# A change to a kernel

A Trainium2 kernel in Tile. Each change is traced through the code before it is run; then its result is given, and at the end why.

## The inputs

From the reference program:

~~~python
kernel_name = 'mk_conv_attn_hybrid_d2_conv_nchw128_f0ea8f'
~~~

The reference program's inputs, by name, type and shape:

~~~text
x: float32 [4, 128, 64, 64]
L0_conv_w_off: float32 [18, 128, 3, 3]
L0_conv_b_off: float32 [18]
L0_conv_w_mask: float32 [9, 128, 3, 3]
L0_conv_b_mask: float32 [9]
L0_conv_weight: float32 [128, 128, 3, 3]
L0_conv_bias: float32 [128]
L1_attn_rx_theta: float32 [8]
L1_attn_ry_theta: float32 [8]
L1_attn_w_comb: float32 [128, 128]
L1_attn_b_comb: float32 [128]
L1_attn_w1: float32 [512, 8]
L1_attn_b1: float32 [512]
L1_attn_w2: float32 [128, 512]
L1_attn_b2: float32 [128]
L1_attn_g1: float32 [128]
L1_attn_beta1: float32 [128]
L1_attn_g2: float32 [128]
L1_attn_beta2: float32 [128]
L1_ffn_router_w: float32 [128, 8]
L1_ffn_router_b: float32 [8]
L1_ffn_expert_w: float32 [8, 128, 128]
L1_ffn_expert_b: float32 [8, 128]
~~~

## The kernel

This version passes the check below. Parts that the changes do not touch are left out, as marked.

~~~python
import math
from contextlib import ExitStack
import concourse.bass as bass
import concourse.tile as tile
from concourse import mybir
from concourse.masks import make_identity
from concourse._compat import with_exitstack
F32 = mybir.dt.float32
I32 = mybir.dt.int32
F32R = mybir.dt.float32r
AF = mybir.ActivationFunctionType
ALU = mybir.AluOpType
AX = mybir.AxisListType
PE = mybir.EngineType.PE
DVE = mybir.EngineType.DVE
PSUM = bass.MemoryType.PSUM
DRAM = bass.MemoryType.DRAM
P = 128
C = 128
HH = 64
WW = 64
NPOS = HH * WW
NBLK = NPOS // P
CH = 512
NCH = NPOS // CH
KK = 9
HEADS = 16
HD = 8
NGRP = 4
FFN = 512
NE = 8
TW = WW + 3
LO = -2.0
HI = HH + 0.5
ROUND = 12582912.0
LAG = 2
SHARE = ((0, 2, 4, 6), (0, 1, 2, 3, 4, 5, 6)) * 2
NKT = 8
NP2 = 8
NV = 4
NF2 = 13
QW = 12
QG = 4 * QW
QR = HEADS * QW + 24
PI2_A = 6.28125
PI2_B = 2.0 * math.pi - PI2_A
SIN = (-0.1666666596354223, 0.00833324210801853, -0.00019822735835019672, 2.6347445557912756e-06)
class Beside:
    STEP = 1.82
    RATE = 0.44
    LATE = 0.50
    def __init__(self):
        self.now = self.credit = self.dve = self.pool = self.bank = 0.0
        self.lock = None
        self.rate = self.RATE
        self.queue = []
    def add(self, name, gen, rank, first=False):
        job = dict(name=name, gen=gen, rank=rank, late=not first, ready=self.now, need=None)
        if self._next(job):
            self.queue.append(job)
            self._sort()
    def _sort(self):
        self.queue.sort(key=lambda j: (j["rank"], j["late"]))
    def _next(self, job):
        job["need"] = next(job["gen"], None)
        return job["need"] is not None
    def _run(self, job):
        pe, dve, lat, hold, _ = job["need"]
        end = self.now
        if pe:
            end = self.now + 0.45 + pe
            self.credit -= pe
        if dve:
            self.dve = max(self.dve, end + (0.2 if pe else 0.0)) + dve
            end = self.dve
        if pe and hold is not None:
            self.bank = end
            self.lock = job if hold else None
        job["ready"] = end + lat if lat >= 0.0 and (pe or lat) else self.now
        self.floor = 0.0
        if not self._next(job):
            self.queue.remove(job)
        job["ready"] = max(job["ready"], self.floor)
    def _fits(self, job, backlog):
        pe, dve, lat, hold, after = job["need"]
        if max(job["ready"], after) > self.now + 0.3:
            return False
        if (dve or not pe) and self.dve - self.now > backlog:
            return False
        return not pe or hold is None or not (
            self.lock not in (None, job) or (self.lock is None and self.bank > self.now + 0.4)
        )
    def step(self, backlog):
        self.now += self.STEP
        self.credit = min(self.credit + self.rate, self.RATE)
        for fills, limit in ((False, min(0.8, backlog)), (True, backlog), (False, backlog)):
            for _ in range(1 if fills else 8):
                job = next(
                    (j for j in self.queue
                     if (j["need"][0] > 0) == fills and self._fits(j, limit)), None
                )
                if job is None or (fills and self.credit - job["need"][0] < -self.LATE):
                    break
                self._run(job)
    def rank(self, name, rank):
        for j in self.queue:
            if j["name"] == name:
                j["rank"] = rank
        self._sort()
    def has(self, name):
        return any(j["name"] == name for j in self.queue)
    def force(self, name):
        job = next(j for j in self.queue if j["name"] == name)
        if self.lock not in (None, job):
            job = self.lock
        pe, dve, lat, hold, after = job["need"]
        self.now = max(self.now, job["ready"], after, self.dve - 2.0, self.bank if pe else 0.0)
        self.credit = 0.0
        self._run(job)
    def gathered(self):
        self.pool = max(self.pool, self.now + 1.0) + 5.2
        return self.pool + 6.0
    def powered(self):
        self.pool = max(self.pool, self.dve + 0.2) + 1.1
        self.floor = self.pool + 0.3
    def drain(self, name=None):
        while True:
            left = [j for j in self.queue if name is None or j["name"] == name]
            if not left:
                return
            job = left[0] if left[0]["need"][3] is None else self.lock or left[0]
            self._run(job)
FREE = -1.0
def need(pe=0.0, dve=0.0, lat=0.0, hold=False, after=0.0):
    return pe, dve, lat, hold, after
def ve(n, ops=1):
    return ops * (0.17 + n / 960.0)
MM256 = 0.44
MM128 = 0.23
def tr(n):
    return 0.13 + 0.115 * n
# ... lines 142 to 164 left out
):
    nc = tc.nc
    NB = x.shape[0]
    xf = x.rearrange("b c h w -> b c (h w)")
    of = out.rearrange("b c h w -> b c (h w)")
    cpool = ctx.enter_context(tc.tile_pool(name="const", bufs=1))
    big = ctx.enter_context(tc.tile_pool(name="big", bufs=1))
    work = ctx.enter_context(tc.tile_pool(name="work", bufs=2))
    dram = ctx.enter_context(tc.tile_pool(name="table", bufs=1, space=DRAM))
    ps_s = ctx.enter_context(tc.tile_pool(name="ps_s", bufs=3, space=PSUM))
    ps_a = ctx.enter_context(tc.tile_pool(name="ps_a", bufs=1, space=PSUM))
    ps_m = ctx.enter_context(tc.tile_pool(name="ps_m", bufs=1, space=PSUM))
    beside = Beside()
    prepared = {}
    progress = {}
    featuring = []
    alone = []
    def misc(name):
        if alone:
            return ps_s.tile([P, 2, 512], F32, tag="sc", name=name)[:, 0, :]
        return ps_m.tile([P, 512], F32, tag="misc", name=name)
    def by_columns(dst, lhsT, rhs, start, stop):
        for c in range(0, P, 32):
            nc.tensor.matmul(
                dst[c : c + 32], lhsT=lhsT[:, c : c + 32], rhs=rhs, start=start, stop=stop
            )
    ident = cpool.tile([P, P], F32, name="ident")
    make_identity(nc, ident)
    expo = cpool.tile([P, 4], F32, name="expo")
    nc.vector.memset(expo, -0.5)
    def load(ap, shape, name):
        t = cpool.tile(shape, F32, name=name)
        nc.scalar.dma_start(out=t, in_=ap)
        return t
    def load_bc(ap, n, name):
        t = cpool.tile([P, n], F32, name=name)
        nc.scalar.dma_start(out=t, in_=ap.to_broadcast([P, n]))
        return t
    gm = load(gmean, [P, P], "gm")
    wom_sb = cpool.tile([P, KK, 32], F32, name="wom_sb")
    nc.vector.memset(wom_sb, 0.0)
    nc.scalar.dma_start(out=wom_sb[:, :, :27], in_=wom)
    bom_sb = cpool.tile([P, 1], F32, name="bom_sb")
# ... lines 208 to 214 left out
    ry_sb = load_bc(ry, HD, "ry_sb")
# ... lines 216 to 218 left out
    vec_sb = cpool.tile([P, 6, C], F32, name="vec_sb")
# ... lines 220 to 222 left out
    rw_sb = cpool.tile([P, 32], F32, name="rw_sb")
# ... lines 224 to 228 left out
    w1_4 = work.tile([32, FFN], F32, tag="f2", name="w1_4", bufs=NF2)
    for i in range(4):
        nc.scalar.dma_start(out=w1_4[HD * i : HD * (i + 1), :], in_=w1)
    is_lo = cpool.tile([32, 1], F32, name="is_lo")
    is_hi = cpool.tile([32, 1], F32, name="is_hi")
    pick = ident[:32, :32].rearrange("p (r l d) -> p l r d", l=2, d=HD)
    nc.vector.tensor_reduce(is_hi, pick[:, 0], AX.XY, ALU.add)
    nc.vector.tensor_reduce(is_lo, pick[:, 1], AX.XY, ALU.add)
    w1_h = work.tile([32, FFN], F32R, tag="f2", name="w1_h", bufs=NF2)
    w1_x = cpool.tile([32, FFN], F32R, name="w1_x")
    nc.vector.tensor_copy(w1_h, w1_4)
    nc.vector.tensor_tensor(w1_4, w1_4, w1_h.bitcast(F32), ALU.subtract)
    nc.vector.tensor_scalar(w1_h, w1_h.bitcast(F32), is_hi, None, ALU.mult)
    nc.vector.scalar_tensor_tensor(w1_x, w1_4, is_lo, w1_h.bitcast(F32), ALU.mult, ALU.add)
    down = cpool.tile([P, NE], F32, name="down")
    for e in range(NE):
        nc.vector.memset(down[:, e : e + 1], float(NE - e))
    def cosine(dst, a, n, r, cost):
        nc.vector.tensor_scalar(n, a, 1.0 / (2.0 * math.pi), ROUND, ALU.mult, ALU.add)
        nc.vector.tensor_scalar(n, n, ROUND, None, ALU.subtract)
        yield need(dve=2 * cost)
        for part in (PI2_A, PI2_B):
            nc.vector.scalar_tensor_tensor(a, n, -part, a, ALU.mult, ALU.add)
        yield need(dve=3 * cost)
        nc.vector.tensor_scalar(n, a, -1.0, -math.pi / 2.0, ALU.mult, ALU.add)
        nc.vector.scalar_tensor_tensor(a, a, -math.pi / 2.0, n, ALU.add, ALU.max)
        yield need(dve=2 * cost)
        nc.vector.tensor_tensor(n, a, a, ALU.mult)
        nc.vector.tensor_scalar(r, n, -SIN[-1], None, ALU.mult)
        yield need(dve=(len(SIN) - 1) * cost)
        for c in SIN[-2::-1]:
            nc.vector.scalar_tensor_tensor(r, r, -c, n, ALU.add, ALU.mult)
        yield need(dve=cost)
        nc.vector.scalar_tensor_tensor(dst, r, -1.0, a, ALU.add, ALU.mult)
    def rsqrt(dst, var, eps, n, tag):
        t = work.tile([P, n], F32, tag=tag, name=tag)
        nc.vector.tensor_scalar(t, var, eps, None, ALU.add)
        nc.gpsimd.tensor_tensor(dst, t, expo[:, :n], ALU.pow)
        beside.powered()
    cry = cpool.tile([P, HD], F32, name="cry")
    cry_n = cpool.tile([P, HD], F32, name="cry_n")
    cry_r = cpool.tile([P, HD], F32, name="cry_r")
    for _ in cosine(cry, ry_sb, cry_n, cry_r, 0.0):
        pass
    NFX = 2
    fxs = []
    for i in range(NFX):
        t = big.tile([P, 4, QR], F32, name=f"fx{i}")
        nc.gpsimd.memset(t, 0.0)
        h = t[:, :, : HEADS * QW].rearrange("p j (h d) -> p j h d", d=QW)
        nc.gpsimd.memset(h[:, :, :, HD : HD + 1], 1.0)
        fxs.append((t, h))
    NTAB = 2
    tabs = []
    zero = work.tile([P, 3, 4 * C], F32, tag="v", name="zero", bufs=NV)[:TW, :2]
    nc.vector.memset(zero, 0.0)
    for i in range(NTAB):
        t = dram.tile([TW * TW, 4 * C], F32, name=f"tab{i}")
        tv = t.rearrange("(y x) c -> y x c", x=TW)
        for s in (0, TW - 2):
            nc.sync.dma_start(out=tv[s : s + 2].rearrange("y x c -> x y c"), in_=zero)
            nc.sync.dma_start(out=tv[2 : TW - 2, s : s + 2, :], in_=zero[: TW - 4])
        tabs.append(t)
    def parked(shape, name, n=2):
        return [
            [dram.tile(shape, F32, name=f"{name}{i}_{c}") for c in range(NCH)] for i in range(n)
        ]
    x2d = parked([P, 4, C], "x2d", NB)
    fqd = parked([NGRP, P, 4, QG + 24], "fqd")
    kTd = parked([P * NGRP, CH], "kTd")
    qTd = parked([P * NGRP, CH], "qTd")
    xtd = parked([P, 4, C], "xtd", NB)
    rdd = parked([HEADS, HD, CH // HD], "rdd", NB)
    atd = parked([NGRP, P, CH], "atd", NB)
    etd = [
        [[dram.tile([P, 4, 4 * P], F32, name=f"etd{g}_{i}_{kt}") for kt in range(4)] for i in range(2)]
        for g in range(NGRP)
    ]
    def group_norm(b, xc, got):
        st = work.tile([P, 8, 6], F32, tag="gn_st", name=f"gn_st{b}")
        for i in range(8):
            yield need(dve=ve(512))
            nc.vector.bn_stats(st[:, i, :], xc[:, 512 * i : 512 * (i + 1)])
        yield need(dve=0.3, lat=0.3)
        mv = work.tile([P, 2], F32, tag="gn_mv", name=f"gn_mv{b}")
        nc.vector.bn_aggr(mv, st)
        yield need(pe=0.31, dve=0.4, lat=0.3)
        pm = misc(f"gn_pm{b}")
        nc.tensor.matmul(pm[:, 0:1], lhsT=gm, rhs=mv[:, 0:1], start=True, stop=True)
        mg = work.tile([P, 1], F32, tag="gn_mg", name=f"gn_mg{b}")
        nc.vector.tensor_copy(mg, pm[:, 0:1])
        d = work.tile([P, 1], F32, tag="gn_d", name=f"gn_d{b}")
        nc.vector.tensor_tensor(d, mv[:, 0:1], mg, ALU.subtract)
        nc.vector.scalar_tensor_tensor(d, d, d, mv[:, 1:2], ALU.mult, ALU.add)
        yield need(pe=0.31, dve=0.2, lat=0.2)
        pv = misc(f"gn_pv{b}")
        nc.tensor.matmul(pv[:, 0:1], lhsT=gm, rhs=d, start=True, stop=True)
        rs = work.tile([P, 1], F32, tag="gn_rs", name=f"gn_rs{b}")
        rsqrt(rs, pv[:, 0:1], 1e-5, 1, "gn_t")
        got.extend((mg, rs))
    def corner_table(b, xc, mg, rs, tab):
        tv = tab.rearrange("(y x) (k c) -> y x k c", x=TW, c=C)
        for ch in range(NBLK // 8):
# ... lines 332 to 334 left out
            tok = work.tile([P, 3, 4 * C], F32, tag="v", name=f"tok{b}_{ch}", bufs=NV)
            tok = tok.rearrange("p k (q c) -> p (k q) c", c=C)[:, :8]
            for i in range(0, 8, 4):
# ... lines 338 to 344 left out
                nc.vector.tensor_copy(
                    tok[:, i : i + 4, :], pt.rearrange("p (i c) -> p i c", c=C)
                )
            for par in range(2):
                for k in range(4):
                    y0 = 16 * ch + par + 2 - k // 2
                    x0 = 2 - k % 2
                    nc.sync.dma_start(
                        out=tv[y0 : y0 + 15 : 2, x0 : x0 + WW, k, :].rearrange("y x c -> x y c"),
                        in_=tok[WW * par : WW * (par + 1)],
                    )
    def offsets(b, xn, idx, wt):
        xn3 = xn.rearrange("p (h w) -> p h w", w=WW)
        HB = NBLK // 2
        for half in range(2):
            blk = slice(HB * half, HB * (half + 1))
            def temp(name, n):
                return work.tile([P, HB, n], F32, tag="p2", name=f"{name}{b}_{half}", bufs=NP2)
# ... lines 363 to 380 left out
            oc = work.tile([P, 512], F32, tag="p2", name=f"oc{b}_{half}", bufs=NP2)
# ... lines 382 to 408 left out
            def of_axis(t, a):
                return t.rearrange("p j (k a) -> p j k a", a=2)[:, :, :, a]
# ... lines 411 to 425 left out
    def deform(b, tab, idx, wt):
        AHEAD = NV - 1
        units = [(j, kg) for j in range(NBLK) for kg in range(3)]
        def gather(j, kg):
            v = work.tile([P, 3, 4 * C], F32, tag="v", name=f"v{b}_{j}_{kg}", bufs=NV)
            for k in range(3):
                kk = 3 * kg + k
                nc.gpsimd.indirect_dma_start(
                    out=v[:, k, :], out_offset=None, in_=tab,
                    in_offset=bass.IndirectOffsetOnAxis(ap=idx[:, j, kk : kk + 1], axis=0),
                )
            return v, beside.gathered()
        def weigh(v, landed, j, kg):
            v4 = v.rearrange("p k (q c) -> p (k q) c", c=C)
            w12 = wt[:, j, 3 * kg : 3 * kg + 3, :].rearrange("p k q -> p (k q)")
            yield need(dve=ve(1536), after=landed)
            nc.vector.tensor_tensor(v4, v4, w12[:, :, None].to_broadcast([P, 12, C]), ALU.mult)
            yield need(dve=ve(768) + ve(384))
            nc.vector.tensor_tensor(v[:, :, : 2 * C], v[:, :, : 2 * C], v[:, :, 2 * C :], ALU.add)
            nc.vector.tensor_tensor(v[:, :, :C], v[:, :, :C], v[:, :, C : 2 * C], ALU.add)
        ahead = [gather(*units[n]) for n in range(AHEAD)]
        yield from weigh(*ahead[0], *units[0])
        for n, (j, kg) in enumerate(units):
# ... lines 449 to 455 left out
            if i == 0 and kg == 0:
                sT = big.tile([P, KK, CH], F32, tag="xs", name=f"sT{b}_{ch}")
                xr = work.tile([P, CH], F32, tag="p2", name=f"xr{b}_{ch}", bufs=NP2)
# ... lines 459 to 485 left out
                nc.tensor.transpose(pt[:, P * k : P * (k + 1)], xr[:, P * k : P * (k + 1)], ident)
            x2 = work.tile([P, 4, C], F32, tag="p2", name=f"x2_{b}_{ch}", bufs=NP2)
            nc.vector.tensor_copy(x2, pt.rearrange("p (i c) -> p i c", c=C))
            nc.sync.dma_start(out=x2d[b][ch], in_=x2)
            mean = work.tile([P, 4], F32, tag="lt_m", name=f"mean{b}_{ch}")
            rstd = work.tile([P, 4], F32, tag="lt_r", name=f"rstd{b}_{ch}")
            if b == 0:
                yield from features(b, ch, x2, mean, rstd)
            else:
                featuring.append(True)
                beside.add("prepare", features(b, ch, x2, mean, rstd), 0.5, True)
    def layer_norm_stats(src, mean, rstd, tag):
        mv = work.tile([P, 4, 2], F32, tag=f"{tag}_mv", name=f"{tag}_mv")
        for i in range(4):
            if i % 2 == 0:
                yield need(dve=2 * (ve(128) + 0.15))
            st = work.tile([P, 6], F32, tag=f"{tag}_st", name=f"{tag}_st", bufs=4)
            nc.vector.bn_stats(st, src[:, i, :])
            nc.vector.bn_aggr(mv[:, i, :], st)
        yield need(dve=0.2, lat=0.2)
        nc.vector.tensor_copy(mean, mv[:, :, 0])
        rsqrt(rstd, mv[:, :, 1], 1e-5, 4, f"{tag}_t")
    def normalized(dst, src, mean, rstd):
        for i in range(4):
            nc.vector.tensor_scalar(
                dst[:, i, :], src[:, i, :], mean[:, i : i + 1], rstd[:, i : i + 1],
                ALU.subtract, ALU.mult,
            )
    def features(b, ch, x2, mean, rstd):
        yield from layer_norm_stats(x2, mean, rstd, "lt")
        def temp(name, shape=(P, 4 * C), dt=F32):
            return work.tile(list(shape), dt, tag="p2", name=f"{name}{b}_{ch}", bufs=NP2)
        fx, f4 = fxs[ch % NFX]
        xt, a, n, r = temp("xt"), temp("ra"), temp("rn"), temp("rr")
        yield need(dve=ve(128, 4))
        normalized(xt.rearrange("p (i c) -> p i c", c=C), x2, mean, rstd)
        nc.sync.dma_start(out=xtd[b][ch].rearrange("p i c -> p (i c)"), in_=xt)
        yield need(dve=ve(512, 2))
        a8 = a.rearrange("p (h d) -> p h d", d=HD)
        x8 = xt.rearrange("p (h d) -> p h d", d=HD)
        nc.vector.tensor_tensor(a8, x8, rx_sb[:, None, :].to_broadcast([P, 64, HD]), ALU.add)
        yield from cosine(a, a, n, r, ve(512))
        c8 = a.rearrange("p (j h d) -> p j h d", j=4, d=HD)
        q8 = n.rearrange("p (j h d) -> p j h d", j=4, d=HD)
        yield need(dve=ve(64, 7))
# ... lines 531 to 533 left out
        yield need(dve=ve(64, 7), lat=0.2)
        nc.vector.tensor_tensor(q8[:, :, :, 1], c8[:, :, :, 0], c8[:, :, :, 1], ALU.mult)
        for d in range(2, HD):
            nc.vector.tensor_tensor(q8[:, :, :, d], q8[:, :, :, d - 1], c8[:, :, :, d], ALU.mult)
        nc.gpsimd.tensor_copy(f4[:, :, :, :HD], q8)
        for g in range(NGRP):
            nc.sync.dma_start(out=fqd[b % 2][ch][g], in_=fx[:, :, QG * g : QG * (g + 1) + 24])
        yield need(pe=tr(4), dve=ve(512, 2))
        pt = misc(f"fT_ps{b}_{ch}")
        for i in range(4):
            nc.tensor.transpose(pt[:, P * i : P * (i + 1)], n[:, P * i : P * (i + 1)], ident)
        hi, lo = temp("hiT"), temp("loT")
        nc.vector.tensor_copy(hi.bitcast(F32R), pt)
        nc.vector.tensor_tensor(lo.bitcast(F32R), pt, hi, ALU.subtract)
        for part, fT in enumerate((hi, lo)):
            kd = kTd[b % 2][ch].rearrange("(h l r d) n -> l r h d n", l=2, r=2, d=HD)
            qd = qTd[b % 2][ch].rearrange("(h r l d) n -> l r h d n", l=2, r=2, d=HD)
            for rep in range(2):
                nc.sync.dma_start(out=kd[part, rep], in_=fT)
                nc.sync.dma_start(out=qd[part, rep], in_=fT)
        prepared[b, ch] = beside.dve + 7.0
        featuring.clear()
    def prepare(b):
        xs = big.tile([P, KK, CH], F32, tag="xs", name=f"xc{b}")
        xc = xs.rearrange("p k n -> p (k n)")[:, :NPOS]
        for i in range(4):
            nc.sync.dma_start(
                out=xc[:, 1024 * i : 1024 * (i + 1)], in_=xf[b, :, 1024 * i : 1024 * (i + 1)]
            )
        tab = tabs[b % NTAB]
        yield need(lat=8.0)
        got = []
        yield from group_norm(b, xc, got)
        yield from corner_table(b, xc, *got, tab)
        idx = work.tile([P, NBLK, KK], I32, tag="idx", name=f"idx{b}", bufs=1)
        wt = work.tile([P, NBLK, KK, 4], F32, tag="wt", name=f"wt{b}", bufs=1)
        yield from offsets(b, xc, idx, wt)
        yield from deform(b, tab, idx, wt)
    def bc4(v):
        return v[:, None, :].to_broadcast([P, 4, C])
    def temp2(name, shape=(P, 4, C)):
        return work.tile(list(shape), F32, tag="f2", name=name, bufs=NF2)
    def transposed(src, tag, got):
        yield need(pe=tr(4), dve=ve(512), lat=0.2)
        pt = misc(f"{tag}_ps")
        for i in range(4):
            nc.tensor.transpose(pt[:, P * i : P * (i + 1)], src[:, i, :], ident)
        t = temp2(f"{tag}T", (P, 512))
        nc.vector.tensor_copy(t, pt)
        got.append(t)
    def attention_out(b, ch, r, aT, a4):
        yield need(dve=ve(512))
        nc.vector.tensor_tensor(r, r, bc4(b_comb), ALU.add)
        yield need(dve=ve(512), lat=0.2)
        nc.vector.tensor_tensor(aT, aT, a4.rearrange("p i c -> p (i c)"), ALU.mult)
        for i in range(4):
            if i % 2 == 0:
                yield need(pe=2 * MM128, dve=ve(512) if i else 0.0, lat=0.0 if i else FREE, hold=not i)
            if i == 0:
                po = misc(f"ao_ps{b}_{ch}")
            by_columns(
                po[:, C * i : C * (i + 1)], aT[:, P * i : P * (i + 1)], wcomb_sb, True, True
            )
        nc.vector.tensor_tensor(r, r, po.rearrange("p (i c) -> p i c", c=C), ALU.add)
        m = work.tile([P, 4], F32, tag="ln_m", name=f"m1{b}_{ch}")
        rs = work.tile([P, 4], F32, tag="ln_r", name=f"r1{b}_{ch}")
        yield from layer_norm_stats(r, m, rs, "ln")
        yield need(dve=ve(128, 4))
        normalized(a4, r, m, rs)
        yield need(dve=ve(512, 2), lat=0.2)
        nc.vector.tensor_tensor(a4, a4, bc4(g1), ALU.mult)
        nc.vector.tensor_tensor(a4, a4, bc4(beta1), ALU.add)
    def feed_forward(b, ch, x4, a4):
        z3 = [
            work.tile([P, 4, HD], F32, tag=f"zf{k}", name=f"zf{k}{b}_{ch}") for k in range(3)
        ]
        zf = z3[0]
        yield need(dve=3 * ve(32))
        nc.vector.tensor_copy(zf, a4[:, :, :HD])
        yield from cosine(zf, *z3, ve(32))
        zx = work.tile([P, 4, 4, HD], F32, tag="zx", name=f"zx{b}_{ch}")
        yield need(dve=ve(32, 4), lat=0.2)
        nc.vector.tensor_tensor(zf, zf, cry[:, None, :].to_broadcast([P, 4, HD]), ALU.mult)
        nc.vector.tensor_copy(zx[:, :, 0, :].bitcast(F32R), zf)
        nc.vector.tensor_tensor(zx[:, :, 2, :].bitcast(F32R), zf, zx[:, :, 0, :], ALU.subtract)
        nc.vector.tensor_copy(zx[:, :, 1::2, :], zx[:, :, 0::2, :])
        yield need(pe=tr(4), dve=ve(512), lat=0.2)
        pz = misc(f"z_ps{b}_{ch}")
        for i in range(4):
            nc.tensor.transpose(
                pz[:32, P * i : P * (i + 1)], zx[:, i].rearrange("p l d -> p (l d)"), ident
            )
        zT = work.tile([32, 512], F32R, tag="f2", name=f"zT{b}_{ch}", bufs=NF2)
        nc.vector.tensor_copy(zT, pz[:32, :])
        hT = []
        for f in range(FFN // P):
            yield need(pe=0.43, dve=ve(512), lat=FREE if f < 3 else 0.2)
            ph = misc(f"h_ps{b}_{ch}_{f}")
            nc.tensor.matmul(ph, lhsT=w1_x[:, P * f : P * (f + 1)], rhs=zT, start=True, stop=True)
            h = temp2(f"h{b}_{ch}_{f}", (P, 512))
            nc.vector.tensor_scalar(h, ph, b1_sb[:, f : f + 1], 0.0, ALU.add, ALU.max)
            hT.append(h)
        yield need(dve=ve(512))
        nc.vector.tensor_tensor(a4, a4, bc4(b2), ALU.add)
        for i in range(4):
            for f in range(FFN // P):
                if f % 2 == 0:
                    last = i == 3 and f == 2
                    yield need(pe=2 * MM128, dve=ve(512) if last else 0.0, lat=0.0 if last else FREE, hold=not last)
                if i == 0 and f == 0:
                    pf = misc(f"f_ps{b}_{ch}")
                by_columns(
                    pf[:, C * i : C * (i + 1)], hT[f][:, P * i : P * (i + 1)], w2_sb[:, f, :],
                    f == 0, f == FFN // P - 1,
                )
        nc.vector.tensor_tensor(a4, a4, pf.rearrange("p (i c) -> p i c", c=C), ALU.add)
        m = work.tile([P, 4], F32, tag="ln_m", name=f"m2{b}_{ch}")
        rs = work.tile([P, 4], F32, tag="ln_r", name=f"r2{b}_{ch}")
        yield from layer_norm_stats(a4, m, rs, "ln")
        yield need(dve=ve(128, 4))
        normalized(a4, a4, m, rs)
        yield need(dve=ve(512, 2))
        nc.vector.tensor_tensor(a4, a4, bc4(g2), ALU.mult)
        nc.vector.tensor_tensor(a4, a4, bc4(beta2), ALU.add)
        yield need(dve=ve(512))
        nc.vector.tensor_tensor(x4, x4, a4, ALU.add)
    def experts(b, ch, x4):
        m = work.tile([P, 4], F32, tag="ln_m", name=f"m3{b}_{ch}")
        rs = work.tile([P, 4], F32, tag="ln_r", name=f"r3{b}_{ch}")
        yield from layer_norm_stats(x4, m, rs, "ln")
        yield need(dve=ve(128, 4), lat=0.2)
        u = temp2(f"u{b}_{ch}")
        normalized(u, x4, m, rs)
        got = []
        yield from transposed(u, f"u{b}_{ch}", got)
        uT = got.pop()
        def small(name, n=NE):
            return work.tile([P, 4, n] if n > 1 else [P, 4], F32, tag=name, name=f"{name}{b}_{ch}")
        def bcx(t):
            return t[:, :, None].to_broadcast([P, 4, NE])
# ... lines 674 to 676 left out
        yield need(pe=MM128, dve=ve(128), lat=0.2)
# ... lines 678 to 683 left out
        lT = work.tile([P, P], F32, tag="lT", name=f"lT{b}_{ch}")
        nc.vector.tensor_copy(lT, pl[:, :P])
        yield need(pe=tr(1), dve=ve(32, 3), lat=2.0)
# ... lines 687 to 708 left out
        yield need(dve=ve(32, 3), lat=0.2)
# ... lines 710 to 712 left out
        yield need(pe=tr(4), dve=ve(512), lat=0.2)
# ... lines 714 to 728 left out
        for i in range(4):
# ... lines 730 to 750 left out
            nc.vector.tensor_tensor(x4[:, i, :], x4[:, i, :], w[:, 0, :], ALU.add)
        got = []
        yield from transposed(x4, f"y{b}_{ch}", got)
        nc.sync.dma_start(out=of[b, :, CH * ch : CH * (ch + 1)], in_=got.pop())
    def finish(b, ch):
        x4 = temp2(f"x4_{b}_{ch}")
        nc.sync.dma_start(out=x4, in_=x2d[b][ch])
        rows = atd[b][ch].rearrange("g (h d) n -> (g h) d n", d=32)
        aT = temp2(f"aT{b}_{ch}", (P, CH))
        nc.sync.dma_start(out=aT, in_=rows[:, :HD])
        rd = work.tile([P, CH // HD], F32, tag="rd", name=f"rd{b}_{ch}")
        nc.sync.dma_start(out=rd, in_=rows[:, HD].rearrange("h (q n) -> h q n", q=HD))
        r = temp2(f"r{b}_{ch}")
        nc.sync.dma_start(out=r, in_=xtd[b][ch])
        yield need(lat=4.0)
        yield need(dve=0.6)
        nc.vector.reciprocal(rd, rd)
        nc.sync.dma_start(out=rdd[b][ch].rearrange("h q n -> (h q) n"), in_=rd)
        a4 = temp2(f"a4_{b}_{ch}")
        nc.sync.dma_start(
            out=a4.rearrange("p i c -> p (i c)"),
            in_=rdd[b][ch].rearrange("h q n -> h (q n)")[:, None, :].to_broadcast([HEADS, HD, CH]),
        )
        yield need(lat=6.0)
        yield from attention_out(b, ch, r, aT, a4)
        yield from feed_forward(b, ch, x4, a4)
        yield from experts(b, ch, x4)
    def park_context(b, g, sc, cu):
        nc.sync.dma_start(out=atd[b][sc][g], in_=cu)
        groups[b, sc] = groups.get((b, sc), 0) + 1
        if groups[b, sc] == NGRP:
            done.append((b, sc))
            if len(active) < 2:
                beside.add("finish", finishing(), 1 + len(active))
    def turn(es, run, t):
        b, g, sc = runs[run][:3]
        c, kt = divmod(t, 4)
        st = work.tile([P, 4, 4, P], F32, tag="st", name=f"st{run}_{t}", bufs=1)
        beside.dve = max(beside.dve, beside.now + 0.9)
        for pr in range(2):
            nc.vector.transpose(
                out=st[:, :, 2 * pr : 2 * pr + 2, :].rearrange("p o h (q j) -> p o (h q) j", j=32),
                in_=es[pr].rearrange("p h (q o i) -> p o (h q) i", o=4, i=32),
            )
            beside.dve += ve(1024)
        turned = etd[g][sc % 2][kt].rearrange("(o i) r x -> r i o x", i=32)
        for r in range(4):
            nc.sync.dma_start(
                out=turned[r], in_=st[32 * r : 32 * (r + 1)].rearrange("p o h x -> p o (h x)")
            )
    def fetch(run, kt):
        e = work.tile([P, 4, 4, P], F32, tag="et", name=f"et{run}_{kt}", bufs=2)
        nc.sync.dma_start(
            out=e.rearrange("p r h x -> p (r h x)"),
            in_=etd[runs[run][1]][takes[run] % 2][kt].rearrange("p r x -> p (r x)"),
        )
        fetched[run, kt] = e, beside.now + 9.0
    def from_turned(run, acc):
        b, g, sc = runs[run][:3]
        qf = keys[b, g, takes[run]][1]
        for kt in range(4):
            e, landed = fetched.pop((run, kt))
            for half in range(2):
                yield need(pe=MM256, hold=None, after=landed)
                for t in (2 * half, 2 * half + 1):
                    for h in range(4):
                        nc.tensor.matmul(
                            acc[32 * h : 32 * (h + 1), P * kt : P * (kt + 1)],
                            lhsT=qf[:, t, QW * h : QW * h + 32],
                            rhs=e[:, :, h, 32 * t : 32 * (t + 1)],
                            start=False, stop=False,
                        )
            if kt + 2 < 4:
                fetch(run, kt + 2)
    keys, queries = {}, {}
    fetched = {}
    groups, done, active = {}, [], []
    def finishing():
        active.append(True)
        while done:
            yield from finish(*done.pop(0))
        active.pop()
    def load_keys(b, g, c):
        k = work.tile([P, CH], F32R, tag="kT", name=f"kT{b}_{g}_{c}", bufs=NKT)
        nc.sync.dma_start(out=k.bitcast(F32), in_=kTd[b % 2][c][P * g : P * (g + 1)])
        q = work.tile([P, 4, QG + 24], F32, tag="qf", name=f"qf{b}_{g}_{c}", bufs=NKT)
        nc.sync.dma_start(out=q, in_=fqd[b % 2][c][g])
        keys[b, g, c] = (k, q)
    def load_queries(run):
        b, g, sc = runs[run][:3]
        if run not in queries and (b, sc) in prepared:
            q = work.tile([P, CH], F32R, tag="qT", name=f"qT{run}", bufs=3)
            nc.sync.dma_start(out=q.bitcast(F32), in_=qTd[b % 2][sc][P * g : P * (g + 1)])
            queries[run] = q
    def scores(run, t):
        b, g = runs[run][:2]
        ps = [
            ps_s.tile([P, 2, 512], F32, tag="sc", name=f"sc{run}_{t}_{pr}") for pr in range(2)
        ]
        kT, qT = keys[b, g, t // 4][0], queries[run]
        for i in range(4):
            h = 32 * i
            nc.tensor.matmul(
                ps[i // 2][:, i % 2, :],
                lhsT=kT[h : h + 32, P * (t % 4) : P * (t % 4 + 1)],
                rhs=qT[h : h + 32, :],
                start=True, stop=True,
            )
        es = []
        for pr in range(2):
            e = work.tile([P, 2, 512], F32, tag="e", name=f"e{run}_{t}_{pr}", bufs=6)
            nc.scalar.activation(e, ps[pr], AF.Exp, scale=1.0 / math.sqrt(HD))
            es.append(e)
        return es
    def context(acc, run, t, es):
        b, g, _, ts, _ = runs[run]
        qf = keys[b, g, t // 4][1]
        for h in range(4):
            nc.tensor.matmul(
                acc[32 * h : 32 * (h + 1), :],
                lhsT=qf[:, t % 4, QW * h : QW * h + 32],
                rhs=es[h // 2][:, h % 2, :],
                start=(t == ts[0]), stop=(t == ts[-1]),
            )
    WHOLE, FIRST, MORE, LAST = range(4)
    every = range(NBLK)
    runs = []
    gives, takes = set(), {}
    for c in range(NCH):
        last = c == NCH - 1
        for sc in range(c):
# ... lines 882 to 890 left out
        for g, sc in order:
# ... lines 892 to 903 left out
    ends = [0]
    for r in runs:
        ends.append(ends[-1] + len(r[3]))
    of_batch = {runs[i][0]: ends[i + 1] for i in range(len(runs))}
    parts = {}
    alone.append(True)
    beside.add("prepare", prepare(0), 2)
    while (0, 0) not in prepared:
        beside.force("prepare")
    alone.clear()
    def at_hand(step):
        run, t = steps[step]
        b, g, sc = runs[run][:3]
        if (b, g) == (0, 0):
            for c in (sc, t // 4):
                if prepared.get((b, c), beside.now + 1.0) > beside.now:
                    return False
                if (b, g, c) not in keys:
                    load_keys(b, g, c)
        load_queries(run)
        return True
    def left(run, c):
        ts = runs[run][3]
        used = [i for i, t in enumerate(ts) if t // 4 == c]
        return used[-1] if used else len(ts) - 6
    es = []
    moved = [0] * len(runs)
    n = issued = begun = 0
    beside.rate = 1.0
    with tc.manual_schedule(engines={PE, DVE}):
        while n < len(steps):
            if issued < len(steps) and issued <= n + LAG and at_hand(issued):
                es.append(scores(*steps[issued]))
                issued += 1
            elif issued <= n:
                if beside.has("prepare"):
                    beside.force("prepare")
                else:
                    beside.now += beside.STEP
                continue
            run, t = steps[n]
            b, g, sc, ts, kind = runs[run]
            following = runs[run + 1] if run + 1 < len(runs) else None
            at = n - ends[run]
            streaming = (b, g) == (0, 0)
# ... lines 949 to 962 left out
            if t == ts[0]:
                acc = ps_a.tile([P, 512], F32, tag="acc", name=f"acc{run}")
# ... lines 965 to 968 left out
            if following:
                if following[0] != b and at == 0:
                    beside.drain("prepare")
                if at == min(4, len(ts) - 1):
                    load_queries(run + 1)
                while following[:2] != (b, g) and moved[run] < NCH and left(run, moved[run]) <= at:
                    load_keys(*following[:2], moved[run])
                    moved[run] += 1
                if run + 1 in takes and at == len(ts) - 5:
                    fetch(run + 1, 0)
                    fetch(run + 1, 1)
# ... lines 980 to 993 left out
            else:
                cu = work.tile([P, 512], F32, tag="cu", name=f"cu{run}")
                if kind == LAST:
                    nc.vector.tensor_tensor(cu, parts.pop(sc), acc, ALU.add)
                else:
                    nc.vector.tensor_copy(cu, acc)
                park_context(b, g, sc, cu)
    alone.append(True)
    beside.drain()
def host_layout(i):
    import numpy as np
    def a(name):
        return np.asarray(i[name])
    def taps(w):
        return w.transpose(1, 2, 3, 0).reshape(C, KK, -1)
    def row(name):
        return a(name).reshape(1, -1)
    pos = np.arange(NPOS)
    tap = np.arange(KK)
    gy = (pos // WW - 1)[:, None] + (tap // 3)[None, :]
    gx = (pos % WW - 1)[:, None] + (tap % 3)[None, :]
    grid = np.stack([gy, gx], -1).reshape(NBLK, P, 18).transpose(1, 0, 2).astype(np.float32)
    ch = np.arange(C)
    gmean = (0.25 * (ch[:, None] // 4 == ch[None, :] // 4)).astype(np.float32)
    v = {
        "x": a("x"),
        "wom": np.concatenate([taps(a("L0_conv_w_off")), taps(a("L0_conv_w_mask"))], axis=2),
        "bom": np.concatenate([row("L0_conv_b_off"), row("L0_conv_b_mask")], axis=1).T,
        "wconv": taps(a("L0_conv_weight")),
        "bconv": row("L0_conv_bias"),
        "rx": row("L1_attn_rx_theta"),
        "ry": row("L1_attn_ry_theta"),
        "wcomb": a("L1_attn_w_comb").T,
        "w1": a("L1_attn_w1").T,
        "b1": a("L1_attn_b1").reshape(FFN // P, P).T,
        "w2": a("L1_attn_w2").T.reshape(FFN // P, P, C).transpose(1, 0, 2),
        "vecs": np.concatenate(
            [
                row("L1_attn_b_comb"), row("L1_attn_g1"), row("L1_attn_beta1"),
                row("L1_attn_b2"), row("L1_attn_g2"), row("L1_attn_beta2"),
            ],
            axis=0,
        ),
        "rw": a("L1_ffn_router_w"),
        "rb": row("L1_ffn_router_b"),
        "ew": a("L1_ffn_expert_w").transpose(1, 0, 2),
        "eb": a("L1_ffn_expert_b"),
        "grid": grid,
        "gmean": gmean,
    }
    return {k: np.ascontiguousarray(t) for k, t in v.items()}
def kernel(**inputs):
# ... lines 1046 to 1051 left out
    for name, t in host_layout(inputs).items():
        arrays[f"in_{name}_dram"] = t
        args.append(
            nc.dram_tensor(
# ... lines 1056 to 1059 left out
    args.append(nc.dram_tensor("out_0_dram", shape, F32, kind="ExternalOutput").ap())
# ... lines 1061 to 1065 left out
~~~

## The check

Each version is built for the chip and then run in the instruction-level simulator with its race detector on. The run must end, and the outputs must be finite and agree with the reference within bounds. A version can fail by a data race, a semaphore race, a deadlock, NaN or inf, wrong values, a read of memory that it has not written, or a refusal by the build. The simulator fills memory that was never written with NaN and refuses most reads of bytes that still belong to an earlier tile. Tile gives a tile its slot at its first write; tiles of one tag take their slots in the order in which the code first writes them, while other ready work may be reordered; a deadlock over slots is found when the kernel is built. The race detector takes semaphore waits and drains, with what follows from them, as order. Queue order serves between TensorE's matmuls and transposes, except in the row-tile case below; on another engine it does not order a compute instruction's write after an earlier compute instruction's read, whatever the distance. It also counts as data races, when nothing orders them, two engines on one PSUM bank and 32-partition quadrant, reads included; two matmuls from different row tiles of one tiling mode into one bank and quadrant; and two Pool instructions in which different Q7 cores both read or both write the same 16 partitions, the cores being counted from each operand's start partition. A wait on an engine's compute instruction covers its earlier compute instructions. Most reads of SBUF or PSUM bytes last written under another tensor's name are refused, padding included.

## Change 1, to the kernel above

~~~diff
--- before.py
+++ after.py
@@ -13,6 +13,8 @@
 AX = mybir.AxisListType
 PE = mybir.EngineType.PE
 DVE = mybir.EngineType.DVE
+SP = mybir.EngineType.SP
+POOL = mybir.EngineType.Pool
 PSUM = bass.MemoryType.PSUM
 DRAM = bass.MemoryType.DRAM
 P = 128
@@ -54,6 +56,16 @@
         self.lock = None
         self.rate = self.RATE
         self.queue = []
+        self.deferred = []
+    def later(self, when, emit):
+        self.deferred.append((when, emit))
+    def flush(self, until=None):
+        while self.deferred:
+            due = min(self.deferred, key=lambda d: d[0])
+            if until is not None and due[0] > until:
+                return
+            self.deferred.remove(due)
+            due[1]()
     def add(self, name, gen, rank, first=False):
         job = dict(name=name, gen=gen, rank=rank, late=not first, ready=self.now, need=None)
         if self._next(job):
@@ -92,6 +104,7 @@
         )
     def step(self, backlog):
         self.now += self.STEP
+        self.flush(self.now)
         self.credit = min(self.credit + self.rate, self.RATE)
         for fills, limit in ((False, min(0.8, backlog)), (True, backlog), (False, backlog)):
             for _ in range(1 if fills else 8):
@@ -116,6 +129,7 @@
         pe, dve, lat, hold, after = job["need"]
         self.now = max(self.now, job["ready"], after, self.dve - 2.0, self.bank if pe else 0.0)
         self.credit = 0.0
+        self.flush(self.now)
         self._run(job)
     def gathered(self):
         self.pool = max(self.pool, self.now + 1.0) + 5.2
@@ -125,6 +139,7 @@
         self.floor = self.pool + 0.3
     def drain(self, name=None):
         while True:
+            self.flush()
             left = [j for j in self.queue if name is None or j["name"] == name]
             if not left:
                 return
@@ -232,14 +247,8 @@
     is_lo = cpool.tile([32, 1], F32, name="is_lo")
     is_hi = cpool.tile([32, 1], F32, name="is_hi")
     pick = ident[:32, :32].rearrange("p (r l d) -> p l r d", l=2, d=HD)
-    nc.vector.tensor_reduce(is_hi, pick[:, 0], AX.XY, ALU.add)
-    nc.vector.tensor_reduce(is_lo, pick[:, 1], AX.XY, ALU.add)
     w1_h = work.tile([32, FFN], F32R, tag="f2", name="w1_h", bufs=NF2)
     w1_x = cpool.tile([32, FFN], F32R, name="w1_x")
-    nc.vector.tensor_copy(w1_h, w1_4)
-    nc.vector.tensor_tensor(w1_4, w1_4, w1_h.bitcast(F32), ALU.subtract)
-    nc.vector.tensor_scalar(w1_h, w1_h.bitcast(F32), is_hi, None, ALU.mult)
-    nc.vector.scalar_tensor_tensor(w1_x, w1_4, is_lo, w1_h.bitcast(F32), ALU.mult, ALU.add)
     down = cpool.tile([P, NE], F32, name="down")
     for e in range(NE):
         nc.vector.memset(down[:, e : e + 1], float(NE - e))
@@ -263,13 +272,22 @@
     def rsqrt(dst, var, eps, n, tag):
         t = work.tile([P, n], F32, tag=tag, name=tag)
         nc.vector.tensor_scalar(t, var, eps, None, ALU.add)
-        nc.gpsimd.tensor_tensor(dst, t, expo[:, :n], ALU.pow)
+        beside.later(
+            beside.dve, lambda: nc.gpsimd.tensor_tensor(dst, t, expo[:, :n], ALU.pow)
+        )
         beside.powered()
     cry = cpool.tile([P, HD], F32, name="cry")
     cry_n = cpool.tile([P, HD], F32, name="cry_n")
     cry_r = cpool.tile([P, HD], F32, name="cry_r")
-    for _ in cosine(cry, ry_sb, cry_n, cry_r, 0.0):
-        pass
+    def settle():
+        nc.vector.tensor_reduce(is_hi, pick[:, 0], AX.XY, ALU.add)
+        nc.vector.tensor_reduce(is_lo, pick[:, 1], AX.XY, ALU.add)
+        nc.vector.tensor_copy(w1_h, w1_4)
+        nc.vector.tensor_tensor(w1_4, w1_4, w1_h.bitcast(F32), ALU.subtract)
+        nc.vector.tensor_scalar(w1_h, w1_h.bitcast(F32), is_hi, None, ALU.mult)
+        nc.vector.scalar_tensor_tensor(w1_x, w1_4, is_lo, w1_h.bitcast(F32), ALU.mult, ALU.add)
+        for _ in cosine(cry, ry_sb, cry_n, cry_r, 0.0):
+            pass
     NFX = 2
     fxs = []
     for i in range(NFX):
@@ -279,16 +297,14 @@
         nc.gpsimd.memset(h[:, :, :, HD : HD + 1], 1.0)
         fxs.append((t, h))
     NTAB = 2
-    tabs = []
+    tabs = [dram.tile([TW * TW, 4 * C], F32, name=f"tab{i}") for i in range(NTAB)]
     zero = work.tile([P, 3, 4 * C], F32, tag="v", name="zero", bufs=NV)[:TW, :2]
-    nc.vector.memset(zero, 0.0)
-    for i in range(NTAB):
-        t = dram.tile([TW * TW, 4 * C], F32, name=f"tab{i}")
-        tv = t.rearrange("(y x) c -> y x c", x=TW)
+    nc.gpsimd.memset(zero, 0.0)
+    def borders(tab):
+        tv = tab.rearrange("(y x) c -> y x c", x=TW)
         for s in (0, TW - 2):
             nc.sync.dma_start(out=tv[s : s + 2].rearrange("y x c -> x y c"), in_=zero)
             nc.sync.dma_start(out=tv[2 : TW - 2, s : s + 2, :], in_=zero[: TW - 4])
-        tabs.append(t)
     def parked(shape, name, n=2):
         return [
             [dram.tile(shape, F32, name=f"{name}{i}_{c}") for c in range(NCH)] for i in range(n)
@@ -345,14 +361,17 @@
                 nc.vector.tensor_copy(
                     tok[:, i : i + 4, :], pt.rearrange("p (i c) -> p i c", c=C)
                 )
-            for par in range(2):
-                for k in range(4):
-                    y0 = 16 * ch + par + 2 - k // 2
-                    x0 = 2 - k % 2
-                    nc.sync.dma_start(
-                        out=tv[y0 : y0 + 15 : 2, x0 : x0 + WW, k, :].rearrange("y x c -> x y c"),
-                        in_=tok[WW * par : WW * (par + 1)],
-                    )
+            def put(ch=ch, tok=tok):
+                for par in range(2):
+                    for k in range(4):
+                        y0 = 16 * ch + par + 2 - k // 2
+                        x0 = 2 - k % 2
+                        queue = nc.scalar if b == 0 and k % 2 else nc.sync
+                        queue.dma_start(
+                            out=tv[y0 : y0 + 15 : 2, x0 : x0 + WW, k].rearrange("y x c -> x y c"),
+                            in_=tok[WW * par : WW * (par + 1)],
+                        )
+            beside.later(beside.dve, put)
     def offsets(b, xn, idx, wt):
         xn3 = xn.rearrange("p (h w) -> p h w", w=WW)
         HB = NBLK // 2
@@ -486,7 +505,7 @@
                 nc.tensor.transpose(pt[:, P * k : P * (k + 1)], xr[:, P * k : P * (k + 1)], ident)
             x2 = work.tile([P, 4, C], F32, tag="p2", name=f"x2_{b}_{ch}", bufs=NP2)
             nc.vector.tensor_copy(x2, pt.rearrange("p (i c) -> p i c", c=C))
-            nc.sync.dma_start(out=x2d[b][ch], in_=x2)
+            beside.later(beside.dve, lambda x2=x2, ch=ch: nc.sync.dma_start(out=x2d[b][ch], in_=x2))
             mean = work.tile([P, 4], F32, tag="lt_m", name=f"mean{b}_{ch}")
             rstd = work.tile([P, 4], F32, tag="lt_r", name=f"rstd{b}_{ch}")
             if b == 0:
@@ -519,7 +538,10 @@
         xt, a, n, r = temp("xt"), temp("ra"), temp("rn"), temp("rr")
         yield need(dve=ve(128, 4))
         normalized(xt.rearrange("p (i c) -> p i c", c=C), x2, mean, rstd)
-        nc.sync.dma_start(out=xtd[b][ch].rearrange("p i c -> p (i c)"), in_=xt)
+        beside.later(
+            beside.dve,
+            lambda: nc.sync.dma_start(out=xtd[b][ch].rearrange("p i c -> p (i c)"), in_=xt),
+        )
         yield need(dve=ve(512, 2))
         a8 = a.rearrange("p (h d) -> p h d", d=HD)
         x8 = xt.rearrange("p (h d) -> p h d", d=HD)
@@ -535,9 +557,11 @@
         nc.vector.tensor_tensor(q8[:, :, :, 1], c8[:, :, :, 0], c8[:, :, :, 1], ALU.mult)
         for d in range(2, HD):
             nc.vector.tensor_tensor(q8[:, :, :, d], q8[:, :, :, d - 1], c8[:, :, :, d], ALU.mult)
-        nc.gpsimd.tensor_copy(f4[:, :, :, :HD], q8)
-        for g in range(NGRP):
-            nc.sync.dma_start(out=fqd[b % 2][ch][g], in_=fx[:, :, QG * g : QG * (g + 1) + 24])
+        beside.later(beside.dve, lambda: nc.gpsimd.tensor_copy(f4[:, :, :, :HD], q8))
+        def put_values():
+            for g in range(NGRP):
+                nc.sync.dma_start(out=fqd[b % 2][ch][g], in_=fx[:, :, QG * g : QG * (g + 1) + 24])
+        beside.later(beside.dve + 2.0, put_values)
         yield need(pe=tr(4), dve=ve(512, 2))
         pt = misc(f"fT_ps{b}_{ch}")
         for i in range(4):
@@ -545,12 +569,14 @@
         hi, lo = temp("hiT"), temp("loT")
         nc.vector.tensor_copy(hi.bitcast(F32R), pt)
         nc.vector.tensor_tensor(lo.bitcast(F32R), pt, hi, ALU.subtract)
-        for part, fT in enumerate((hi, lo)):
+        def put(part, fT):
             kd = kTd[b % 2][ch].rearrange("(h l r d) n -> l r h d n", l=2, r=2, d=HD)
             qd = qTd[b % 2][ch].rearrange("(h r l d) n -> l r h d n", l=2, r=2, d=HD)
             for rep in range(2):
                 nc.sync.dma_start(out=kd[part, rep], in_=fT)
                 nc.sync.dma_start(out=qd[part, rep], in_=fT)
+        beside.later(beside.dve - ve(512), lambda: put(0, hi))
+        beside.later(beside.dve, lambda: put(1, lo))
         prepared[b, ch] = beside.dve + 7.0
         featuring.clear()
     def prepare(b):
@@ -561,6 +587,9 @@
                 out=xc[:, 1024 * i : 1024 * (i + 1)], in_=xf[b, :, 1024 * i : 1024 * (i + 1)]
             )
         tab = tabs[b % NTAB]
+        if b == 0:
+            for t in tabs:
+                borders(t)
         yield need(lat=8.0)
         got = []
         yield from group_norm(b, xc, got)
@@ -568,6 +597,8 @@
         idx = work.tile([P, NBLK, KK], I32, tag="idx", name=f"idx{b}", bufs=1)
         wt = work.tile([P, NBLK, KK, 4], F32, tag="wt", name=f"wt{b}", bufs=1)
         yield from offsets(b, xc, idx, wt)
+        if b == 0:
+            settle()
         yield from deform(b, tab, idx, wt)
     def bc4(v):
         return v[:, None, :].to_broadcast([P, 4, C])
@@ -751,7 +782,11 @@
             nc.vector.tensor_tensor(x4[:, i, :], x4[:, i, :], w[:, 0, :], ALU.add)
         got = []
         yield from transposed(x4, f"y{b}_{ch}", got)
-        nc.sync.dma_start(out=of[b, :, CH * ch : CH * (ch + 1)], in_=got.pop())
+        y = got.pop()
+        beside.later(
+            beside.dve,
+            lambda: nc.sync.dma_start(out=of[b, :, CH * ch : CH * (ch + 1)], in_=y),
+        )
     def finish(b, ch):
         x4 = temp2(f"x4_{b}_{ch}")
         nc.sync.dma_start(out=x4, in_=x2d[b][ch])
@@ -763,25 +798,28 @@
         r = temp2(f"r{b}_{ch}")
         nc.sync.dma_start(out=r, in_=xtd[b][ch])
         yield need(lat=4.0)
-        yield need(dve=0.6)
+        yield need(dve=0.6, lat=0.1)
         nc.vector.reciprocal(rd, rd)
+        yield need(lat=3.5)
         nc.sync.dma_start(out=rdd[b][ch].rearrange("h q n -> (h q) n"), in_=rd)
+        yield need(lat=6.0)
         a4 = temp2(f"a4_{b}_{ch}")
         nc.sync.dma_start(
             out=a4.rearrange("p i c -> p (i c)"),
             in_=rdd[b][ch].rearrange("h q n -> h (q n)")[:, None, :].to_broadcast([HEADS, HD, CH]),
         )
-        yield need(lat=6.0)
         yield from attention_out(b, ch, r, aT, a4)
         yield from feed_forward(b, ch, x4, a4)
         yield from experts(b, ch, x4)
     def park_context(b, g, sc, cu):
-        nc.sync.dma_start(out=atd[b][sc][g], in_=cu)
-        groups[b, sc] = groups.get((b, sc), 0) + 1
-        if groups[b, sc] == NGRP:
-            done.append((b, sc))
-            if len(active) < 2:
-                beside.add("finish", finishing(), 1 + len(active))
+        def put():
+            nc.sync.dma_start(out=atd[b][sc][g], in_=cu)
+            groups[b, sc] = groups.get((b, sc), 0) + 1
+            if groups[b, sc] == NGRP:
+                done.append((b, sc))
+                if len(active) < 2:
+                    beside.add("finish", finishing(), 1 + len(active))
+        beside.later(beside.dve, put)
     def turn(es, run, t):
         b, g, sc = runs[run][:3]
         c, kt = divmod(t, 4)
@@ -794,17 +832,23 @@
             )
             beside.dve += ve(1024)
         turned = etd[g][sc % 2][kt].rearrange("(o i) r x -> r i o x", i=32)
-        for r in range(4):
-            nc.sync.dma_start(
-                out=turned[r], in_=st[32 * r : 32 * (r + 1)].rearrange("p o h x -> p o (h x)")
-            )
+        def put():
+            for r in range(4):
+                nc.sync.dma_start(
+                    out=turned[r], in_=st[32 * r : 32 * (r + 1)].rearrange("p o h x -> p o (h x)")
+                )
+            turning.discard((g, sc % 2, kt))
+        turning.add((g, sc % 2, kt))
+        beside.later(beside.dve, put)
     def fetch(run, kt):
+        if (runs[run][1], takes[run] % 2, kt) in turning:
+            beside.flush()
         e = work.tile([P, 4, 4, P], F32, tag="et", name=f"et{run}_{kt}", bufs=2)
         nc.sync.dma_start(
             out=e.rearrange("p r h x -> p (r h x)"),
             in_=etd[runs[run][1]][takes[run] % 2][kt].rearrange("p r x -> p (r x)"),
         )
-        fetched[run, kt] = e, beside.now + 9.0
+        fetched[run, kt] = e, beside.now + 12.0
     def from_turned(run, acc):
         b, g, sc = runs[run][:3]
         qf = keys[b, g, takes[run]][1]
@@ -823,6 +867,7 @@
             if kt + 2 < 4:
                 fetch(run, kt + 2)
     keys, queries = {}, {}
+    turning = set()
     fetched = {}
     groups, done, active = {}, [], []
     def finishing():
@@ -906,11 +951,6 @@
         ends.append(ends[-1] + len(r[3]))
     of_batch = {runs[i][0]: ends[i + 1] for i in range(len(runs))}
     parts = {}
-    alone.append(True)
-    beside.add("prepare", prepare(0), 2)
-    while (0, 0) not in prepared:
-        beside.force("prepare")
-    alone.clear()
     def at_hand(step):
         run, t = steps[step]
         b, g, sc = runs[run][:3]
@@ -930,7 +970,13 @@
     moved = [0] * len(runs)
     n = issued = begun = 0
     beside.rate = 1.0
-    with tc.manual_schedule(engines={PE, DVE}):
+    with tc.manual_schedule(engines={PE, DVE, SP, POOL}):
+        alone.append(True)
+        beside.add("prepare", prepare(0), 2)
+        while (0, 0) not in prepared:
+            beside.force("prepare")
+        beside.flush()
+        alone.clear()
         while n < len(steps):
             if issued < len(steps) and issued <= n + LAG and at_hand(issued):
                 es.append(scores(*steps[issued]))
@@ -972,7 +1018,10 @@
                 if at == min(4, len(ts) - 1):
                     load_queries(run + 1)
                 while following[:2] != (b, g) and moved[run] < NCH and left(run, moved[run]) <= at:
-                    load_keys(*following[:2], moved[run])
+                    beside.later(
+                        beside.now + 1.2 * beside.STEP,
+                        lambda k=(*following[:2], moved[run]): load_keys(*k),
+                    )
                     moved[run] += 1
                 if run + 1 in takes and at == len(ts) - 5:
                     fetch(run + 1, 0)
@@ -998,8 +1047,8 @@
                 else:
                     nc.vector.tensor_copy(cu, acc)
                 park_context(b, g, sc, cu)
-    alone.append(True)
-    beside.drain()
+        alone.append(True)
+        beside.drain()
 def host_layout(i):
     import numpy as np
     def a(name):
~~~

### Trace

1. The hunks, in order.
- `SP` and `POOL` are named.
- `Beside` gains `later` and `flush`; `step` and `force` call `flush(self.now)`, and `drain` calls `flush()`.
- The `w1_x`, `is_lo`, `is_hi` and `cry` work moves into `settle()`; `w1_4` (tag `f2`) lives longer.
- The GpSimd `pow` in `rsqrt` is deferred to `beside.dve`.
- `zero` (tag `v`) is set by GpSimd; the border DMAs move into `prepare(0)`.
- Deferred: stores to `tab`, `x2d`, `xtd`, `fqd`, `kTd`, `qTd`, `of`, `atd`, `etd`, the `f4` copy, and `load_keys` for the following group.
- `finish`: yields are moved; the `lat=6.0` yield now precedes the `a4` load.
- `fetch` flushes when its `etd` tile is in `turning`.
- `manual_schedule` covers SP and POOL, the prologue and the final drain.

2. Basis. Tile draws dependencies from the order in which instructions are traced. Deferral therefore breaks the kernel where a reader is traced before its deferred writer, or an overwriter before a deferred reader.

3. `rsqrt`: is the `pow` traced before the reader of `dst`? The due time is D = `beside.dve` at the call. `powered()` sets `pool = max(pool, dve + 0.2) + 1.1` and `floor = pool + 0.3`, so `floor` is at least D + 1.6. In `_run`, `self.floor = 0.0` precedes `_next`, and `ready = max(ready, floor)` follows it. In `force`, `now` rises to at least `ready`, then `flush(self.now)` emits the `pow`. In `step`, `_fits` requires `ready <= now + 0.3`, so `now >= D + 1.3`, and the flush at the head of that step covers anything queued earlier. A job that queued its `pow` within the current step could rerun only if `now >= D + 1.3`. The segments holding `rsqrt` carry `dve=0.2`, so `self.dve >= now + 0.2` and D exceeds `now`. That rerun cannot happen.

4. Is there a yield between `rsqrt` and its reader? In `features`, `attention_out`, `feed_forward` and `experts`, `yield need(dve=ve(128, 4)...)` stands between `layer_norm_stats` and `normalized`. In `corner_table`, lines 332 to 334, where `rs` may first be read, are left out; every other helper opens with a yield. In `drain`, `flush()` without a limit precedes each `_run`. With the `force` redirection `job = self.lock`, `ready` is taken from the job that actually runs. These paths close.

5. `f4` copy, `put_values` and `q8`. `q8` is a view of `n`. After the deferred copy is queued, `n` is only read by the transposes. The copy is due at D1 and `put_values` at D1 + 2.0, and `flush` picks the minimum time, so the copy comes first. `fx` is reused at `ch + 2`, many time units later. The zero memset on `fx` and the copy are both Pool instructions on all 128 partitions, ordered by Tile's write-after-write edge.

6. Readers of `kTd`, `qTd` and `fqd`. The stores are due at or before D2 = `beside.dve` of the last segment, or D1 + 2.0, with D2 ≥ D1 + 1.4. `prepared = D2 + 7.0`. `at_hand` refuses while `prepared.get(...) > beside.now` for `sc` and `t // 4`. Is `now` ever raised without a flush? `beside.now += beside.STEP` does so when `issued <= n` and no "prepare" job remains. For batch 0 the last `features` call is a `yield from` at the end of `deform`, so the job leaves the queue in the segment that queues `put(0, hi)` and `put(1, lo)` for chunk 7. If the main loop then runs out of steps that avoid chunk 7, it advances `now` by 1.82 per trip with `continue`. No flush occurs on that path. Once `now >= D2 + 7`, `load_keys(0, 0, 7)` is traced before the stores to `kTd[0][7]`.

7. Does that path occur? The runs are built per `c` with `for sc in range(c)`, which suggests that work arrives in chunk order, and `streaming` marks `(0, 0)`. The order (lines 882 to 903) and the calls to `beside.step` (lines 949 to 993) are left out. Each chunk adds about 2c + 1 chunk pairs of 4 steps; chunk 6 adds about 52 steps of 1.82, near 95 units. A chunk of `prepare` costs 12 units of three gathers at 5.2 each, about 62, plus `features`. Early the attention waits on `prepare` through `force`, which flushes; late the supply of steps roughly matches the preparation. If steps remain when chunk 7 completes, `step` flushes by D2. The printed lines do not settle this.

8. A second early reader: `load_queries(run + 1)` tests only `(b, sc) in prepared`, with no time. The key enters `prepared` in the segment that queues the `qTd` stores. If `following` has `sc` equal to a chunk just prepared, and `at == min(4, len(ts) - 1)` falls before `now` reaches D2, the load of `qTd[0][sc]` is traced ahead of its stores and reads unwritten DRAM. The window is the DVE backlog, one or two steps per chunk. It matters only during streaming, for the run that first queries a new chunk. At a batch boundary, `beside.drain("prepare")` at `at == 0` loops back to `flush()` after the last `_run`, which closes it there. For chunk 0 the added `beside.flush()` closes it.

9. Deferred `load_keys` for the following group, due at `now + 2.18`, two steps on. `left` returns the last use of chunk c, or `len(ts) - 6`. For a run over all 32 blocks, chunk c is queued at `at = 4c + 3`, and chunk 7 at 31. The next run needs chunk 7 at its t = 28. Chunk 0 is needed by `scores` with LAG 2, long after it was queued. A late key would raise a lookup error in the build; for ascending `ts` there is margin.

10. `turn`. `st` has `bufs=1`. If the next `turn` writes its `st` on DVE before the previous `put` is traced, the new tile waits on SP stores traced later. Of DVE's work those stores need only the earlier transposes, so they proceed unless SP holds an earlier DMA that depends on later DVE work. `fetch` flushes through `turning`, so `etd` is written first. The earlier fetches of the same `etd` tile are traced before the later store.

11. `finish`. It is added inside `put`, after the fourth `atd` store; `x2d` and `xtd` were flushed long before. The `a4` load now shares a segment that ends at the first yield of `attention_out`, and the read of `a4` follows it in trace order. In the final `drain`, `flush()` precedes `left`, so jobs added by `put` are seen and the last `of` store is emitted.

12. `settle` and `zero`. `settle()` precedes `deform(0)`, hence every `feed_forward`. `w1_4` is written first, then `w1_h`, before any other `f2` tile; 2 of 13 slots. `zero` is read by `borders` for both tables before the first `tok`, so its `v` slot frees. ACT-issued plain fp32 DMAs are legal. The border stores and the corner stores overlap in `tab`, border first in trace order.

13. Fixed SP and POOL order with slots `p2` (8), `kT`/`qf` (8), `qT` (3): an SP load waiting on a slot blocks later stores. Loads are mostly traced after the last use of the key they displace, and no cycle shows in the printed lines.

14. Weighing. No fault is certain. The possible ones rank: a read of unwritten `qTd` or `kTd` (steps 8 and 6), then a slot deadlock under the fixed SP order. Both depend on timing set in unseen lines. The riskiest new access is the `qTd` load in `load_queries`, closed at chunk 0 and batch boundaries by `beside.flush()` and `drain`. A pass is the forecast, narrowly.

Verdict before the run: it passes the check (chance of passing: 52 in 100).

### Result

The version produced NaN or inf.

~~~text
NonfiniteError: kTd0_7_211 has 65536 nan elements, 100%
~~~

## Trying a fix

Step 6 found it. The 65536 NaN elements are one `[128, 512]` read of `kTd[0][7]` by `load_keys`, likely after idle `beside.now += beside.STEP` trips. The repair must emit the deferred stores before any load; flushing in both loaders also closes step 8's `qTd` window.

~~~diff
--- before.py
+++ after.py
@@ -877,4 +877,5 @@
         active.pop()
     def load_keys(b, g, c):
+        beside.flush(prepared[b, c])
         k = work.tile([P, CH], F32R, tag="kT", name=f"kT{b}_{g}_{c}", bufs=NKT)
         nc.sync.dma_start(out=k.bitcast(F32), in_=kTd[b % 2][c][P * g : P * (g + 1)])
@@ -885,4 +886,5 @@
         b, g, sc = runs[run][:3]
         if run not in queries and (b, sc) in prepared:
+            beside.flush(prepared[b, sc])
             q = work.tile([P, CH], F32R, tag="qT", name=f"qT{run}", bufs=3)
             nc.sync.dma_start(out=q.bitcast(F32), in_=qTd[b % 2][sc][P * g : P * (g + 1)])
~~~

Every `kTd`, `qTd` and `fqd` store is due before `prepared[b, c]`, so both loaders now trace after their stores on every path. No tile is added, and the flushed work depends only on instructions already traced. The nested flush is safe because an entry is removed before it is called. What remains is a slot cycle under the fixed SP order, or a race that this first fault hid. Chance of passing: 77 in 100.

The patched version passed the check.

The pass confirms that tracing the stores before the loaders' reads removes the NaN; it was not run on a chip. It tests neither flush alone, so step 8's window is not shown to have been open. "the flushed work depends only on instructions already traced" is too strong: a flushed `load_keys` may wait for slot readers traced later. `load_queries` gives up some deferral, emitting entries due up to `prepared[b, sc]`. The idle branch still lacks a flush.

## Why change 1 failed

The rule comes from the code: a store queued by `beside.later` is traced only when `flush` runs, and an instruction traced before its writer has no dependency on it. In the passing kernel the stores were traced inside `features`, before `prepared` was set. A chip would likely be harmed too (not run): the Trainium skill, "DMA: Bandwidth & Descriptors", states that only a wait on the completion semaphore orders a DMA read after a DMA write.

The trace in hindsight. Step 6 reached the fault, and step 7 set it aside with "the supply of steps roughly matches the preparation", an estimate that the printed lines do not support. `units` holds 32 × 3 = 96 entries, 12 per chunk, each with one `gathered()` call of 5.2, so the 62 is right for a chunk's gathers; the 95 assumed an order of runs that is not printed. The printed code held a stronger sign: the branch `beside.now += beside.STEP` runs only when attention waits with no "prepare" job left, which for batch 0 means the gate of the last chunk. It was the one printed advance of `now` that the change left without a flush. That the idle branch let the load through is inferred from the printed lines: the error names the tile and not the path, and the loop's lines 949 to 962 and 980 to 993 are left out. Step 4's "every other helper opens with a yield" is false as written: `finish` opens with loads and `deform` with gathers, though neither begins by reading a result of `rsqrt`. Step 14 ranked the `qTd` load of step 8 first; the failing run stopped at `kTd`, and the patched version flushes in `load_queries` as well, so the runs do not show whether that window was ever hit.

To carry over. When a change defers the tracing of stores until a modelled clock passes their due time, list every line that advances that clock and check that it flushes, or that the reader itself flushes as in the patch, before a reader gated on the clock is traced. A reader with no gate on the clock needs the same check. Here the place to test is the last chunk, after the producing job has left the queue.
